# A change to a kernel

A Trainium2 kernel in Tile for eight cores. Each change is traced through the code before it is run; then its result is given, and at the end why.

## The inputs

From the reference program:

~~~python
kernel_name = 'mk_hybrid_d1_jaxref_r4_1b2991'
~~~

The reference program's inputs, by name, type and shape, before any split over the cores:

~~~text
L0_attn_a_x: bfloat16 [2, 1024, 1024]
L0_attn_a_w_attn: bfloat16 [3072, 1024]
L0_attn_a_w_proj: bfloat16 [1024, 1024]
L0_attn_a_adapter_wte: bfloat16 [10, 1024]
L0_attn_a_gating: bfloat16 [1]
L0_attn_b_Wqk_w: bfloat16 [256, 1024]
L0_attn_b_Wqk_b: bfloat16 [256]
L0_attn_b_Wv_w: bfloat16 [128, 1024]
L0_attn_b_Wv_b: bfloat16 [128]
L0_attn_b_Wo_w: bfloat16 [1024, 128]
L0_attn_b_Wo_b: bfloat16 [1024]
L0_ffn_W_base: bfloat16 [1024, 1024]
L0_ffn_b_base: bfloat16 [1024]
L0_ffn_W_router: bfloat16 [8, 1024]
L0_ffn_b_router: bfloat16 [8]
L0_ffn_lora_A: bfloat16 [8, 1024, 16]
L0_ffn_lora_B: bfloat16 [8, 16, 1024]
~~~

## The kernel

This version passes the check below.

~~~python
import numpy as np
from concourse import bass, mybir
from concourse.kernels.custom_comms.operand import DstId, remote_transfer
from concourse.libnrt import (
    PhysicalAddress,
    get_dma_mask_from_physical,
    logical_to_physical_core_id,
)
F32, BF, F16 = mybir.dt.float32, mybir.dt.bfloat16, mybir.dt.float16
AF = mybir.ActivationFunctionType
ALU = mybir.AluOpType
AX = mybir.AxisListType.X
POOL = mybir.EngineType.Pool
ARMS = 256
ALL = [list(range(8))]
def input_shard_spec():
    return {"L0_attn_a_x": ("core_a", None, None)}
def _phys(arm, rank):
    lg = arm.logical % 128
    return logical_to_physical_core_id(
        lg - lg % 8 + rank, arm.node_id_4 & 1, trn_type="TRN2"
    )
def _mask(src, dst, taken, want):
    free = get_dma_mask_from_physical(src, dst) & ~taken
    mine = [e for e in range(16) if free >> e & 1][:want]
    assert len(mine) == want, (src, dst, hex(free))
    return sum(1 << e for e in mine)
def _send(dst_phys, engines, sem, src, dst):
    pa = PhysicalAddress.from_phys(dst_phys)
    return remote_transfer(
        dst_ids=[DstId(rid=pa.rid, pnc=pa.pnc)],
        dma_engine_mask=engines,
        remote_sem=sem,
        src=src,
        dst=dst,
    )
def _consts():
    ident = np.eye(128, dtype=np.float32)
    rot = np.zeros((128, 128), np.float32)
    for m in range(128):
        if m % 32 < 16:
            rot[m + 16, m] = -1.0
        else:
            rot[m - 16, m] = 1.0
    theta = 1.0 / 10000.0 ** (np.arange(0, 32, 2, dtype=np.float32) / 32)
    ang = np.arange(1024, dtype=np.float32)[None, :] * theta[np.arange(128) % 16][:, None]
    blk = (np.arange(128)[:, None] // 32 == np.arange(128)[None, :] // 32)
    onesrow = np.zeros((128, 128), np.float32)
    onesrow[::32] = 1.0
    c16 = np.concatenate([ident, rot, blk.astype(np.float32), onesrow, np.cos(ang), np.sin(ang)], 1)
    inv = np.tile(1.0 / np.arange(1, 9, dtype=np.float32), (128, 1))
    c32 = np.concatenate([ident, np.ones((128, 128), np.float32), inv], 1)
    return c16.astype(np.float16), c32.astype(np.float32)
def kernel(tc, ins, outs):
    nc = tc.nc
    I = {k.replace("L0_", ""): v for k, v in ins.items()}
    out = outs[0]
    c16n, c32n = _consts()
    c16d = nc.inline_tensor(c16n, name="c16")
    c32d = nc.inline_tensor(c32n, name="c32")
    mm = nc.tensor.matmul
    V, S, G, P = nc.vector, nc.scalar, nc.gpsimd, nc.tensor
    pid = nc.partition_id()
    grp = pid % 4
    x = I["attn_a_x"]
    from contextlib import ExitStack
    with ExitStack() as es:
        sb = es.enter_context(tc.sbuf_pool(name="sb", bufs=1))
        ps = es.enter_context(tc.psum_pool(name="ps", bufs=1))
        es1 = ExitStack()
        s1 = es1.enter_context(tc.sbuf_pool(name="s1", bufs=1))
        wk = es1.enter_context(tc.sbuf_pool(name="wk1", bufs=2))
        def T(shape, dt, name):
            return sb.tile(shape, dt, name=name)
        def T1(shape, dt, name):
            return s1.tile(shape, dt, name=name)
        def W(shape, dt, tag, bufs=2):
            return wk.tile(shape, dt, name=tag, tag=tag, bufs=bufs)
        def PA(shape=(128, 512), dt=F32):
            return ps.tile(list(shape), dt, name="A", tag="A", bufs=4)
        def PS():
            return ps.tile([128, 1024], F32, name="S", tag="S", bufs=2)
        c16 = T([128, c16n.shape[1]], F16, "c16s")
        c32 = T([128, c32n.shape[1]], F32, "c32s")
        ident, rot = c16[:, 0:128], c16[:, 128:256]
        blk, onesr16 = c16[:, 256:384], c16[:, 384:512]
        cos, sin = c16[:, 512:1536], c16[:, 1536:2560]
        ident32, ones32, invk = c32[:, 0:128], c32[:, 128:256], c32[:, 256:264]
        xT = T1([128, 8, 1024], BF, "xT")
        waT = T1([128, 8, 768], BF, "waT")
        xn = [s1.tile([128, 1024], BF, name="xn", tag="xn", bufs=4) for _ in range(8)]
        wa = I["attn_a_w_attn"].rearrange("(s r) c -> s r c", s=3)
        xt_src = x[0]
        for t in range(8):
            S.dma_start(out=xn[t][:], in_=xt_src[t * 128:(t + 1) * 128, :])
        G.dma_start(out=c32[:], in_=c32d[:, :])
        G.dma_start(out=c16[:], in_=c16d[:, :])
        nc.sync.dma_start_transpose(out=xT[:, :, 0:512], in_=xt_src[0:512, :])
        for s in range(3):
            nc.sync.dma_start_transpose(
                out=waT[:, :, s * 256:(s + 1) * 256], in_=wa[s, bass.ds(grp * 256, 256), :]
            )
        nc.sync.dma_start_transpose(out=xT[:, :, 512:1024], in_=xt_src[512:1024, :])
        wte = T1([10, 1024], BF, "wte")
        wr = T([8, 1024], BF, "wr")
        G.dma_start(out=wte[:], in_=I["attn_a_adapter_wte"][:, :])
        G.dma_start(out=wr[:], in_=I["ffn_W_router"][:, :])
        gat = T([128, 1], BF, "gat")
        G.dma_start(out=gat[:], in_=I["attn_a_gating"][:].rearrange("(o n) -> o n", o=1).to_broadcast([128, 1]))
        wpT = sb.tile([128, 8, 1024], BF, name="wpT", tag="wpf")
        sb0 = sb
        wbT = T([128, 8, 1024], BF, "wbT")
        wqkr = T([128, 8, 256], BF, "wqkr")
        wvr = T([128, 8, 128], BF, "wvr")
        nc.sync.dma_start_transpose(out=wpT[:], in_=I["attn_a_w_proj"][:, :])
        nc.sync.dma_start_transpose(out=wbT[:], in_=I["ffn_W_base"][:, :])
        nc.sync.dma_start_transpose(out=wqkr[:], in_=I["attn_b_Wqk_w"][:, :])
        nc.sync.dma_start_transpose(out=wvr[:], in_=I["attn_b_Wv_w"][:, :])
        xo = T([128, 2, 1024], BF, "xo")
        nc.sync.dma_start(
            out=xo[:], in_=x[0, bass.ds(grp * 256, 256), :].rearrange("(t p) c -> p t c", p=128)
        )
        woN = T([128, 8, 128], BF, "woN")
        nc.sync.dma_start(out=woN[:], in_=I["attn_b_Wo_w"].rearrange("(t p) c -> p t c", p=128))
        lA = T([128, 8, 8, 16], BF, "lA")
        for c in range(8):
            nc.sync.dma_start(
                out=lA[:, c], in_=I["ffn_lora_A"][:, c * 128:(c + 1) * 128, :].rearrange("e p r -> p e r")
            )
        lB = T([128, 1024], BF, "lB")
        nc.sync.dma_start(out=lB[:], in_=I["ffn_lora_B"].rearrange("e r o -> (e r) o"))
        bb = T([128, 1024], BF, "bb")
        nc.sync.dma_start(out=bb[:], in_=I["ffn_b_base"].rearrange("(o n) -> o n", o=1).to_broadcast([128, 1024]))
        wob = T([128, 1024], BF, "wob")
        nc.sync.dma_start(out=wob[:], in_=I["attn_b_Wo_b"].rearrange("(o n) -> o n", o=1).to_broadcast([128, 1024]))
        brt = T([128, 8], BF, "brt")
        nc.sync.dma_start(out=brt[:], in_=I["ffn_b_router"].rearrange("(o n) -> o n", o=1).to_broadcast([128, 8]))
        bqk = T([1, 256], BF, "bqk")
        nc.sync.dma_start(out=bqk[:], in_=I["attn_b_Wqk_b"].rearrange("(o n) -> o n", o=1))
        bv = T([1, 128], BF, "bv")
        nc.sync.dma_start(out=bv[:], in_=I["attn_b_Wv_b"].rearrange("(o n) -> o n", o=1))
        identb = T([128, 128], BF, "identb")
        V.tensor_copy(identb[:], ident)
        onesrow = T([128, 128], BF, "onesrow")
        V.tensor_copy(onesrow[:], onesr16)
        oneb = T([128, 128], BF, "oneb")
        V.memset(oneb[:], 1.0)
        one1 = T([1, 256], BF, "one1")
        V.memset(one1[:], 1.0)
        neghalf = T([128, 8], F32, "neghalf")
        G.memset(neghalf[:], -0.5)
        mwide = T1([128, 1920], BF, "mwide")
        G.memset(mwide[:], 0.0)
        G.affine_select(
            mwide[:], mwide[:], pattern=[[-1, 1920]], compare_op=ALU.is_ge, fill=-1e30,
            base=896, channel_multiplier=1,
        )
        mv = T([128, 8, 2], F32, "mv")
        rstd = T([128, 8], F32, "rstd")
        veps = T([128, 8], F32, "veps")
        cosr = T1([128, 1024], F32, "cosr")
        sinr = T1([128, 1024], F32, "sinr")
        nm = T1([1, 1024], F16, "nm")
        wsr = T1([1, 768], F16, "wsr")
        def bn(src, dst):
            st = W([128, 2, 6], F32, "bnst", 4)
            V.bn_stats(st[:, 0, :], src[:, 0:512])
            V.bn_stats(st[:, 1, :], src[:, 512:1024])
            V.bn_aggr(dst, st[:].rearrange("p a b -> p (a b)"))
        def stats(h):
            for t in range(4 * h, 4 * h + 4):
                bn(xn[t][:], mv[:, t, :])
            sl = slice(4 * h, 4 * h + 4)
            V.tensor_scalar(veps[:, sl], mv[:, sl, 1], 1e-5, None, ALU.add)
            G.tensor_tensor(rstd[:, sl], veps[:, sl], neghalf[:, 0:4], ALU.pow)
            rb = PA()
            mr = PA()
            for u in range(4):
                t = 4 * h + u
                dg = W([128, 128], F32, "dg", 2)
                V.tensor_scalar(dg[:], ident32, rstd[:, t:t + 1], None, ALU.mult)
                mm(rb[:, u * 128:(u + 1) * 128], ones32, dg[:], start=True, stop=True)
                mm(mr[0:1, u * 128:(u + 1) * 128], mv[:, t, 0:1], ident32, start=True, stop=True)
            cs = slice(512 * h, 512 * h + 512)
            S.mul(nm[0:1, cs], mr[0:1, :], -1.0)
            V.tensor_tensor(cosr[:, cs], rb[:], cos[:, cs], ALU.mult)
            V.tensor_tensor(sinr[:, cs], rb[:], sin[:, cs], ALU.mult)
        qT = T1([128, 2, 1024], F16, "qT")
        kT = T1([128, 2, 1024], F16, "kT")
        vv = T1([128, 8, 256], F16, "vv")
        def qk(h, which, i):
            col = which * 256 + i * 128
            cs = slice(512 * h, 512 * h + 512)
            p = PA()
            for c in range(8):
                mm(p[:], waT[:, c, col:col + 128], xT[:, c, cs], start=(c == 0), stop=False)
            mm(p[:], wsr[0:1, col:col + 128], nm[0:1, cs], start=False, stop=True)
            qb = W([128, 512], F16, "qb")
            S.copy(qb[:], p[:])
            r = PA()
            mm(r[:], rot, qb[:], start=True, stop=True)
            t1 = W([128, 512], F16, "t1")
            V.tensor_tensor(t1[:], p[:], cosr[:, cs], ALU.mult)
            t2 = W([128, 512], F16, "t2")
            V.tensor_tensor(t2[:], r[:], sinr[:, cs], ALU.mult)
            dst = (qT, kT)[which]
            V.tensor_tensor(dst[:, i, cs], t1[:], t2[:], ALU.add)
        def vproj(t):
            p = PA()
            ts = slice(t * 128, t * 128 + 128)
            for c in range(8):
                mm(p[:, 0:256], xT[:, c, ts], waT[:, c, 512:768], start=(c == 0), stop=False)
            mm(p[:, 0:256], nm[0:1, ts], wsr[0:1, 512:768], start=False, stop=True)
            V.tensor_scalar(vv[:, t, :], p[:, 0:256], rstd[:, t:t + 1], None, ALU.mult)
        stats(0)
        for lo, n in ((0, 512), (512, 256)):
            p = PA()
            for c in range(8):
                mm(p[0:1, 0:n], oneb[:, 0:1], waT[:, c, lo:lo + n], start=(c == 0), stop=(c == 7))
            S.copy(wsr[0:1, lo:lo + n], p[0:1, 0:n])
        for t in range(4):
            vproj(t)
        for i in range(2):
            qk(0, 0, i)
            qk(0, 1, i)
        stats(1)
        for t in range(4, 8):
            vproj(t)
        for i in range(2):
            qk(1, 0, i)
            qk(1, 1, i)
        wteT = T1([128, 8, 128], BF, "wteT")
        G.memset(wteT[:], 0.0)
        wrT = T([128, 8, 8], BF, "wrT")
        p = PA((128, 1024), BF)
        for c in range(8):
            P.transpose(p[:, c * 16:c * 16 + 10], wte[:, c * 128:(c + 1) * 128], identb[0:10, 0:10])
            P.transpose(p[:, 256 + c * 8:256 + c * 8 + 8], wr[:, c * 128:(c + 1) * 128], identb[0:8, 0:8])
        pv = p[:, 0:128].rearrange("p (c n) -> p c n", c=8)
        for j in range(4):
            V.tensor_copy(wteT[:, :, 32 * j:32 * j + 10], pv[:, :, 0:10])
        V.tensor_copy(wrT[:], p[:, 256:320].rearrange("p (c n) -> p c n", c=8))
        akb = T([128, 2, 128], F16, "akb")
        avb = T([128, 2, 128], F16, "avb")
        for i in range(2):
            p = PA()
            for c in range(8):
                mm(p[:, 0:128], waT[:, c, 256 + i * 128:384 + i * 128], wteT[:, c, :], start=(c == 0), stop=(c == 7))
            V.tensor_tensor(akb[:, i, :], p[:, 0:128], blk, ALU.mult)
        p = PA()
        for c in range(8):
            mm(p[:, 0:256], wteT[:, c, :], waT[:, c, 512:768], start=(c == 0), stop=(c == 7))
        for i in range(2):
            V.tensor_tensor(avb[:, i, :], p[:, i * 128:(i + 1) * 128], blk, ALU.mult)
        ya = T1([128, 2, 1024], F16, "ya")
        for h in range(2):
            pa = W([128, 32, 32], F16, "pa", 1)
            G.memset(pa[:], 0.0)
            sa = PS()
            for u in range(4):
                q0 = (4 * h + u) * 128
                for i in range(2):
                    mm(sa[:, (u * 2 + i) * 128:(u * 2 + i + 1) * 128], qT[:, i, q0:q0 + 128], akb[:, i, :],
                       start=True, stop=True)
            sv = sa[:].rearrange("p (g n) -> p g n", n=32)[:, :, 0:10]
            mx = W([128, 32], F32, "amx", 1)
            V.tensor_reduce(mx[:], sv, AX, ALU.max)
            sx = W([128, 32, 10], F32, "asx", 1)
            V.tensor_tensor(sx[:], sv, mx[:].rearrange("p (g o) -> p g o", o=1).to_broadcast([128, 32, 10]), ALU.subtract)
            ex = W([128, 32, 10], F32, "aex", 1)
            S.activation(ex[:], sx[:], AF.Exp, scale=1.0 / 32.0)
            sm = W([128, 32], F32, "asm", 1)
            V.tensor_reduce(sm[:], ex[:], AX, ALU.add)
            rc = W([128, 32], F32, "arc", 1)
            V.reciprocal(rc[:], sm[:])
            rg = W([128, 32], F32, "arg", 1)
            V.tensor_scalar(rg[:], rc[:], gat[:, 0:1], None, ALU.mult)
            V.tensor_tensor(pa[:, :, 0:10], ex[:], rg[:].rearrange("p (g o) -> p g o", o=1).to_broadcast([128, 32, 10]), ALU.mult)
            pat = PA((128, 1024), F16)
            for u in range(4):
                for i in range(2):
                    g0 = (u * 2 + i) * 4
                    P.transpose(pat[:, i * 512 + u * 128:i * 512 + (u + 1) * 128],
                                pa[:, g0:g0 + 4, :].rearrange("p g n -> p (g n)"), ident)
            pas = W([128, 1024], F16, "pas", 1)
            V.tensor_copy(pas[:], pat[:])
            for i in range(2):
                p = PA()
                mm(p[:], avb[:, i, :], pas[:, i * 512:(i + 1) * 512], start=True, stop=True)
                S.copy(ya[:, i, h * 512:(h + 1) * 512], p[:])
        yT = T([128, 2, 1024], F16, "yT")
        yA = T([128, 8, 256], F16, "yA")
        kvA = T([128, 4, 1024], F16, "kvA")
        mxa = T1([128, 16, 4], F32, "mxa")
        mt = T1([128, 8, 128], BF, "mt")
        G.memset(mt[:], 0.0)
        mrow = T1([128, 2, 1024], BF, "mrow")
        def max_pass(i):
            for qt in range(8):
                L = (qt + 1) * 128
                for j in range(4):
                    r = slice(32 * j, 32 * j + 32)
                    s = PS()
                    for k0 in range(0, L, 512):
                        n = min(512, L - k0)
                        mm(s[:, k0:k0 + n], qT[r, i, qt * 128:qt * 128 + 128], kT[r, i, k0:k0 + n],
                           start=True, stop=True)
                    dm = W([128, 1024], BF, "dm", 2)
                    V.tensor_tensor_reduce(
                        dm[:, 0:L], s[:, 0:L], mwide[:, 896 - 128 * qt:896 - 128 * qt + L], 1.0, -1e30,
                        ALU.add, ALU.max, mxa[:, i * 8 + qt, j:j + 1],
                    )
            V.tensor_scalar(mt[:].rearrange("p t (j n) -> p t j n", n=32)[:, :, :, 0], mxa[:, i * 8:i * 8 + 8, :],
                            -1.0, None, ALU.mult)
            pt = PA((128, 1024), BF)
            for qt in range(8):
                P.transpose(pt[:, qt * 128:qt * 128 + 128], mt[:, qt, :], identb[:])
            V.tensor_copy(mrow[:, i, :], pt[:])
        def attn(i, Q):
            yp, dp = PA(), PA()
            nkb = 4 * Q + 4
            for kb in range(nkb):
                q0 = max(512 * Q, 128 * kb)
                w = 512 * (Q + 1) - q0
                o = q0 - 512 * Q
                ks = slice(kb * 128, kb * 128 + 128)
                pts = []
                for jj in range(2):
                    s = PS()
                    for j2 in range(2):
                        j = 2 * jj + j2
                        r = slice(32 * j, 32 * j + 32)
                        mm(s[:, j2 * 512:j2 * 512 + w], kT[r, i, ks], qT[r, i, q0:q0 + w], start=True, stop=False)
                        mm(s[:, j2 * 512:j2 * 512 + w], onesrow[r, :], mrow[r, i, q0:q0 + w], start=False, stop=True)
                    pt = W([128, 2, 512], BF, "pt", 4)
                    S.activation(pt[:, :, 0:w], s[:].rearrange("p (j q) -> p j q", j=2)[:, :, 0:w], AF.Exp,
                                 scale=float(32 ** -0.5))
                    if q0 == 128 * kb:
                        G.affine_select(pt[:, :, 0:128], pt[:, :, 0:128], pattern=[[0, 2], [1, 128]],
                                        compare_op=ALU.is_ge, fill=0.0, base=0, channel_multiplier=-1)
                    pts.append(pt)
                for lhs_ones, acc in ((False, yp), (True, dp)):
                    for j in range(4):
                        r = slice(32 * j, 32 * j + 32)
                        l = oneb[:, 0:32] if lhs_ones else vv[:, kb, i * 128 + 32 * j:i * 128 + 32 * j + 32]
                        mm(acc[r, o:512], l, pts[j // 2][:, j % 2, 0:w], start=(kb == 0), stop=(kb == nkb - 1))
            rc = W([128, 512], F32, "rc", 2)
            V.reciprocal(rc[:], dp[:])
            yn = W([128, 512], F32, "yn", 2)
            V.tensor_tensor(yn[:], yp[:], rc[:], ALU.mult)
            cs = slice(512 * Q, 512 * Q + 512)
            G.tensor_tensor(yT[:, i, cs], yn[:], ya[:, i, cs], ALU.add)
        ec = ExitStack()
        cc = ec.enter_context(tc.collective(replica_groups=ALL, shared_outs=[yA[:], kvA[:]], sems=3, alternate_barrier_sems=True))
        for i in range(2):
            max_pass(i)
            for Q in range(2):
                attn(i, Q)
                for arm in tc.SwitchCoreId([POOL], n=ARMS):
                    me = arm.logical % 8
                    g, ch = me % 4, me - me % 4
                    src = _phys(arm, me)
                    taken, tr = 0, []
                    for d in (2 * Q, 2 * Q + 1):
                        dst = _phys(arm, ch + d)
                        m = _mask(src, dst, taken, 8)
                        taken |= m
                        tr.append(_send(dst, m, cc.sems[i].sem, yT[:, i, d * 256:(d + 1) * 256], yA[:, 2 * g + i, :]))
                    cc.remote_dma_fused(tr)
        for i in range(2):
            cc.wait_inc(cc.sems[i], 32, acquire=[yA[:, k, :] for k in range(i, 8, 2)])
        es1.close()
        sb = es.enter_context(tc.sbuf_pool(name="s2", bufs=1, reuse_waits="tile"))
        wk = es.enter_context(tc.sbuf_pool(name="wk2", bufs=2, reuse_waits="tile"))
        woP = sb.tile([128, 8, 256], BF, name="woP", tag="x13")
        G.memset(woP[:], 0.0)
        G.tensor_copy(woP[:].rearrange("p t (h e) -> p t h e", e=32)[:, :, :, 0:16],
                      woN[:].rearrange("p t (h e) -> p t h e", e=16))
        woT = T([128, 2, 1024], BF, "woT")
        for i in range(2):
            p = PA((128, 1024), BF)
            for t in range(8):
                P.transpose(p[:, t * 128:(t + 1) * 128], woP[:, t, i * 128:(i + 1) * 128], identb[:])
            S.copy(woT[:, i, :], p[:])
        wq2 = T([128, 8, 8, 32], BF, "wq2")
        wk2 = T([128, 8, 8, 32], BF, "wk2")
        wv2 = T([128, 8, 8, 32], BF, "wv2")
        rawqk = wqkr[:].rearrange("p c (h e two) -> p (c h) e two", e=16, two=2)
        for n, w2 in enumerate((wq2, wk2)):
            G.memset(w2[:], 0.0)
            G.tensor_copy(w2[:].rearrange("p c h e -> p (c h) e")[:, :, 0:16], rawqk[:, :, :, n])
        G.memset(wv2[:], 0.0)
        G.tensor_copy(wv2[:].rearrange("p c h e -> p (c h) e")[:, :, 0:16],
                      wvr[:].rearrange("p c (h e) -> p (c h) e", e=16))
        bias2 = T([1, 3, 8, 32], BF, "bias2")
        G.memset(bias2[:], 0.0)
        for n in range(2):
            G.tensor_copy(bias2[0:1, n, :, 0:16], bqk[0:1, :].rearrange("p (h e two) -> p h e two", e=16, two=2)[:, :, :, n])
        G.tensor_copy(bias2[0:1, 2, :, 0:16], bv[0:1, :].rearrange("p (h e) -> p h e", e=16))
        x1 = sb.tile([128, 2, 1024], F32, name="x1", tag="x13")
        for t in range(2):
            p = PS()
            for n, c in enumerate((0, 2, 4, 6, 1, 3, 5, 7)):
                for o in range(2):
                    mm(p[:, o * 512:(o + 1) * 512], yA[:, c, t * 128:(t + 1) * 128], wpT[:, c, o * 512:(o + 1) * 512],
                       start=(n == 0), stop=(n == 7))
            for o in range(2):
                os_ = slice(o * 512, (o + 1) * 512)
                V.tensor_tensor(x1[:, t, os_], p[:, os_], xo[:, t, os_], ALU.add)
        def lnT(xt, t, hT):
            m2 = W([128, 2], F32, "m2", 2)
            bn(xt, m2[:])
            ve = W([128, 1], F32, "ve", 2)
            V.tensor_scalar(ve[:], m2[:, 1:2], 1e-5, None, ALU.add)
            rs = W([128, 1], F32, "rs", 2)
            G.tensor_tensor(rs[:], ve[:], neghalf[:, 0:1], ALU.pow)
            h = W([128, 1024], F16, "h", 2)
            V.tensor_scalar(h[:], xt, m2[:, 0:1], rs[:], ALU.subtract, ALU.mult)
            p = PA((128, 1024), F16)
            for c in range(8):
                P.transpose(p[:, c * 128:(c + 1) * 128], h[:, c * 128:(c + 1) * 128], ident)
            V.tensor_copy(hT[:, :, t * 128:(t + 1) * 128], p[:].rearrange("p (c n) -> p c n", c=8))
        def ffn(xin, xout, tag):
            hT = W([128, 8, 256], F16, "hT", 2)
            for t in range(2):
                xb = W([128, 1024], F32, "xb", 2)
                G.tensor_tensor(xb[:], xin[:, t, :], bb[:], ALU.add)
                lnT(xin[:, t, :], t, hT)
                ts = slice(t * 128, t * 128 + 128)
                lg = PA()
                for c in range(8):
                    mm(lg[:, 0:8], hT[:, c, ts], wrT[:, c, :], start=(c == 0), stop=(c == 7))
                z = W([128, 8], F32, "z", 2)
                V.tensor_tensor(z[:], lg[:, 0:8], brt[:], ALU.add)
                zs = W([128, 8], F32, "zs", 2)
                V.max(zs[:], z[:])
                cu = W([128, 8], F32, "cu", 2)
                V.tensor_tensor_scan(cu[:], ones32[:, 0:8], zs[:], 0.0, ALU.mult, ALU.add)
                tk = W([128, 8], F32, "tk", 2)
                V.scalar_tensor_tensor(tk[:], cu[:], -1.0, invk, ALU.add, ALU.mult)
                nt = W([128, 1], F32, "nt", 2)
                V.tensor_reduce(nt[:], tk[:], AX, ALU.max, negate=True)
                wx = W([128, 8, 16], F16, "wx", 2)
                V.tensor_scalar(wx[:], z[:].rearrange("p (e o) -> p e o", o=1).to_broadcast([128, 8, 16]), nt[:], 0.0,
                                ALU.add, ALU.max)
                hA = PA()
                mm(hA[:, 0:128], wx[:].rearrange("p e r -> p (e r)"), ident, start=True, stop=True)
                wxT = W([128, 128], F32, "wxT", 2)
                S.copy(wxT[:], hA[:, 0:128])
                hB = PA()
                for c in range(8):
                    mm(hB[:, 0:128], lA[:, c].rearrange("p e r -> p (e r)"), hT[:, c, ts], start=(c == 0), stop=(c == 7))
                hw = W([128, 128], F16, "hw", 2)
                V.tensor_tensor(hw[:], hB[:, 0:128], wxT[:], ALU.mult)
                p = PS()
                for o in range(2):
                    os_ = slice(o * 512, (o + 1) * 512)
                    for c in range(8):
                        mm(p[:, os_], hT[:, c, ts], wbT[:, c, os_], start=(c == 0), stop=False)
                    mm(p[:, os_], hw[:], lB[:, os_], start=False, stop=True)
                    V.tensor_tensor(xout[:, t, os_], p[:, os_], xb[:, os_], ALU.add)
        x2 = T([128, 2, 1024], F32, "x2")
        ffn(x1, x2, "f1")
        hT = W([128, 8, 256], F16, "hT", 2)
        x2b = [W([128, 1024], F32, "xb", 2) for _ in range(2)]
        for t in range(2):
            G.tensor_tensor(x2b[t][:], x2[:, t, :], wob[:], ALU.add)
            lnT(x2[:, t, :], t, hT)
        q2 = T([128, 2, 256], F16, "q2")
        kv = T([128, 1024], F16, "kv")
        for n, w2 in ((1, wk2), (0, wq2)):
            p = PA()
            for i in range(2):
                for c in range(8):
                    mm(p[:, i * 256:(i + 1) * 256], w2[:, c, 4 * i:4 * i + 4, :].rearrange("p h e -> p (h e)"), hT[:, c, :],
                       start=(c == 0), stop=False)
                mm(p[:, i * 256:(i + 1) * 256], bias2[0:1, n, 4 * i:4 * i + 4, :].rearrange("p h e -> p (h e)"), one1[0:1, :],
                   start=False, stop=True)
            dst = kv[:, 0:512] if n == 1 else q2[:].rearrange("p i q -> p (i q)")
            S.copy(dst, p[:])
        p = PA()
        for t in range(2):
            for c in range(8):
                mm(p[:, t * 256:(t + 1) * 256], hT[:, c, t * 128:(t + 1) * 128], wv2[:, c].rearrange("p h e -> p (h e)"),
                   start=(c == 0), stop=False)
            mm(p[:, t * 256:(t + 1) * 256], one1[0:1, 0:128], bias2[0:1, 2].rearrange("p h e -> p (h e)"),
               start=False, stop=True)
        V.tensor_copy(kv[:, 512:1024], p[:])
        for arm in tc.SwitchCoreId([POOL], n=ARMS):
            me = arm.logical % 8
            g, ch = me % 4, me - me % 4
            src = _phys(arm, me)
            taken, tr = 0, []
            for d in range(4):
                dst = _phys(arm, ch + d)
                m = _mask(src, dst, taken, 4)
                taken |= m
                tr.append(_send(dst, m, cc.sems[2].sem, kv[:, :], kvA[:, g, :]))
            cc.remote_dma_fused(tr)
        cc.wait_inc(cc.sems[2], 16, acquire=[kvA[:]])
        ec.close()
        mxb = T([128, 4, 4], F32, "mxb")
        mtb = T([128, 4, 128], BF, "mtb")
        G.memset(mtb[:], 0.0)
        mrb = T([128, 2, 256], BF, "mrb")
        y2 = T([128, 2, 256], F16, "y2")
        for i in range(2):
            for qt in range(2):
                for j in range(4):
                    r = slice(32 * j, 32 * j + 32)
                    s = PS()
                    for kk in range(4):
                        mm(s[:, kk * 256:(kk + 1) * 256], q2[r, i, qt * 128:qt * 128 + 128],
                           kvA[r, kk, i * 256:(i + 1) * 256], start=True, stop=True)
                    V.tensor_reduce(mxb[:, i * 2 + qt, j:j + 1], s[:], AX, ALU.max, negate=True)
            V.tensor_copy(mtb[:, 2 * i:2 * i + 2, :].rearrange("p t (j n) -> p t j n", n=32)[:, :, :, 0], mxb[:, 2 * i:2 * i + 2, :])
            pt = PA((128, 1024), BF)
            for qt in range(2):
                P.transpose(pt[:, qt * 128:qt * 128 + 128], mtb[:, 2 * i + qt, :], identb[:])
            V.tensor_copy(mrb[:, i, :], pt[:, 0:256])
        for i in range(2):
            yp, dp = PA(), PA()
            for kk in range(4):
                pts = []
                for jj in range(2):
                    s = PS()
                    for j2 in range(2):
                        j = 2 * jj + j2
                        r = slice(32 * j, 32 * j + 32)
                        for tt in range(2):
                            c0 = j2 * 512 + tt * 256
                            mm(s[:, c0:c0 + 256], kvA[r, kk, i * 256 + tt * 128:i * 256 + tt * 128 + 128], q2[r, i, :],
                               start=True, stop=False)
                            mm(s[:, c0:c0 + 256], onesrow[r, :], mrb[r, i, :], start=False, stop=True)
                    pt = W([128, 2, 512], BF, "pt", 4)
                    S.activation(pt[:].rearrange("p a b -> p (a b)"), s[:], AF.Exp)
                    pts.append(pt)
                for lhs_ones, acc in ((False, yp), (True, dp)):
                    for tt in range(2):
                        for j in range(4):
                            r = slice(32 * j, 32 * j + 32)
                            vo = 512 + tt * 256 + i * 128 + 32 * j
                            l = oneb[:, 0:32] if lhs_ones else kvA[:, kk, vo:vo + 32]
                            mm(acc[r, 0:256], l, pts[j // 2][:, j % 2, tt * 256:(tt + 1) * 256],
                               start=(kk == 0 and tt == 0), stop=(kk == 3 and tt == 1))
            rc = W([128, 512], F32, "rc", 2)
            V.reciprocal(rc[:, 0:256], dp[:, 0:256])
            V.scalar_tensor_tensor(y2[:, i, :], yp[:, 0:256], float(128 ** -0.5), rc[:, 0:256], ALU.mult, ALU.mult)
        x3 = sb.tile([128, 2, 1024], F32, name="x3", tag="x13")
        for t in range(2):
            p = PS()
            for i in range(2):
                for o in range(2):
                    mm(p[:, o * 512:(o + 1) * 512], y2[:, i, t * 128:(t + 1) * 128], woT[:, i, o * 512:(o + 1) * 512],
                       start=(i == 0), stop=(i == 1))
            for o in range(2):
                os_ = slice(o * 512, (o + 1) * 512)
                V.tensor_tensor(x3[:, t, os_], p[:, os_], x2b[t][:, os_], ALU.add)
        x4 = T([128, 2, 1024], BF, "x4")
        ffn(x3, x4, "f2")
        fin = [sb0.tile([128, 8, 1024], BF, name="fin0", tag="wpf"), T([128, 8, 1024], BF, "fin1")]
        ov = out.rearrange("b (g t p) c -> t (b g) p c", g=4, p=128)
        with tc.collective(replica_groups=ALL, shared_outs=[fin[0][:], fin[1][:]], sems=2, alternate_barrier_sems=True) as cc:
            for t in range(2):
                for arm in tc.SwitchCoreId([POOL], n=ARMS):
                    me = arm.logical % 8
                    src, dst = _phys(arm, me), _phys(arm, 0)
                    cc.remote_dma_fused([_send(dst, get_dma_mask_from_physical(src, dst), cc.sems[t].sem, x4[:, t, :], fin[t][:, me, :])])
            for arm in tc.SwitchCoreId([POOL], n=ARMS):
                me = arm.logical % 8
                if me == 0:
                    dst = _phys(arm, 0)
                    n = sum(bin(get_dma_mask_from_physical(_phys(arm, r), dst)).count("1") for r in range(8))
                    for t in range(2):
                        cc.wait_inc(cc.sems[t], n, acquire=[fin[t][:]])
        with tc.If(pid == 0):
            for t in range(2):
                for r in range(8):
                    eng = nc.sync if r % 2 == 0 else nc.scalar
                    eng.dma_start(out=ov[t, r], in_=fin[t][:, r, :])
~~~

## The check

Each version is built for the chip and then run in the instruction-level simulator with its race detector on. The run must end, and the outputs must be finite and agree with the reference within bounds. A version can fail by a data race, a semaphore race, a deadlock, NaN or inf, wrong values, a read of memory that it has not written, or a refusal by the build. The simulator fills memory that was never written with NaN and refuses most reads of bytes that still belong to an earlier tile. Tile gives a tile its slot at its first write; tiles of one tag take their slots in the order in which the code first writes them, while other ready work may be reordered; a deadlock over slots is found when the kernel is built. The race detector takes semaphore waits and drains, with what follows from them, as order. Queue order serves between TensorE's matmuls and transposes, except in the row-tile case below; on another engine it does not order a compute instruction's write after an earlier compute instruction's read, whatever the distance. It also counts as data races, when nothing orders them, two engines on one PSUM bank and 32-partition quadrant, reads included; two matmuls from different row tiles of one tiling mode into one bank and quadrant; and two Pool instructions in which different Q7 cores both read or both write the same 16 partitions, the cores being counted from each operand's start partition. A wait on an engine's compute instruction covers its earlier compute instructions. Most reads of SBUF or PSUM bytes last written under another tensor's name are refused, padding included.

## Change 1, to the kernel above

~~~diff
--- before.py
+++ after.py
@@ -12,6 +12,7 @@
 AX = mybir.AxisListType.X
 POOL = mybir.EngineType.Pool
 ARMS = 256
+THRESH = 115200.0
 ALL = [list(range(8))]
 def input_shard_spec():
     return {"L0_attn_a_x": ("core_a", None, None)}
@@ -80,27 +81,28 @@
             return ps.tile(list(shape), dt, name="A", tag="A", bufs=4)
         def PS():
             return ps.tile([128, 1024], F32, name="S", tag="S", bufs=2)
-        c16 = T([128, c16n.shape[1]], F16, "c16s")
+        c16 = T([128, 512], F16, "c16s")
+        cs16 = T1([128, 2048], F16, "cs16")
         c32 = T([128, c32n.shape[1]], F32, "c32s")
         ident, rot = c16[:, 0:128], c16[:, 128:256]
         blk, onesr16 = c16[:, 256:384], c16[:, 384:512]
-        cos, sin = c16[:, 512:1536], c16[:, 1536:2560]
+        cos, sin = cs16[:, 0:1024], cs16[:, 1024:2048]
         ident32, ones32, invk = c32[:, 0:128], c32[:, 128:256], c32[:, 256:264]
-        xT = T1([128, 8, 1024], BF, "xT")
+        hTa = T1([128, 8, 1024], F16, "hTa")
         waT = T1([128, 8, 768], BF, "waT")
-        xn = [s1.tile([128, 1024], BF, name="xn", tag="xn", bufs=4) for _ in range(8)]
+        wan = T1([128, 3, 2, 1024], BF, "wan")
+        xn = [T1([128, 1024], BF, f"xn{t}") for t in range(8)]
         wa = I["attn_a_w_attn"].rearrange("(s r) c -> s r c", s=3)
         xt_src = x[0]
-        for t in range(8):
-            S.dma_start(out=xn[t][:], in_=xt_src[t * 128:(t + 1) * 128, :])
+        G.dma_start(out=c16[:], in_=c16d[:, 0:512])
+        for t in range(4):
+            nc.sync.dma_start(out=xn[t][:], in_=xt_src[t * 128:(t + 1) * 128, :])
+        for s in (1, 0, 2):
+            S.dma_start(out=wan[:, s], in_=wa[s, bass.ds(grp * 256, 256), :].rearrange("(t p) c -> p t c", p=128))
+        G.dma_start(out=cs16[:], in_=c16d[:, 512:2560])
+        for t in range(4, 8):
+            nc.sync.dma_start(out=xn[t][:], in_=xt_src[t * 128:(t + 1) * 128, :])
         G.dma_start(out=c32[:], in_=c32d[:, :])
-        G.dma_start(out=c16[:], in_=c16d[:, :])
-        nc.sync.dma_start_transpose(out=xT[:, :, 0:512], in_=xt_src[0:512, :])
-        for s in range(3):
-            nc.sync.dma_start_transpose(
-                out=waT[:, :, s * 256:(s + 1) * 256], in_=wa[s, bass.ds(grp * 256, 256), :]
-            )
-        nc.sync.dma_start_transpose(out=xT[:, :, 512:1024], in_=xt_src[512:1024, :])
         wte = T1([10, 1024], BF, "wte")
         wr = T([8, 1024], BF, "wr")
         G.dma_start(out=wte[:], in_=I["attn_a_adapter_wte"][:, :])
@@ -145,6 +147,8 @@
         V.tensor_copy(onesrow[:], onesr16)
         oneb = T([128, 128], BF, "oneb")
         V.memset(oneb[:], 1.0)
+        blk4 = T1([128, 32], BF, "blk4")
+        V.tensor_copy(blk4[:], blk[:, 0:128:4])
         one1 = T([1, 256], BF, "one1")
         V.memset(one1[:], 1.0)
         neghalf = T([128, 8], F32, "neghalf")
@@ -155,80 +159,73 @@
             mwide[:], mwide[:], pattern=[[-1, 1920]], compare_op=ALU.is_ge, fill=-1e30,
             base=896, channel_multiplier=1,
         )
-        mv = T([128, 8, 2], F32, "mv")
-        rstd = T([128, 8], F32, "rstd")
-        veps = T([128, 8], F32, "veps")
-        cosr = T1([128, 1024], F32, "cosr")
-        sinr = T1([128, 1024], F32, "sinr")
-        nm = T1([1, 1024], F16, "nm")
-        wsr = T1([1, 768], F16, "wsr")
         def bn(src, dst):
             st = W([128, 2, 6], F32, "bnst", 4)
             V.bn_stats(st[:, 0, :], src[:, 0:512])
             V.bn_stats(st[:, 1, :], src[:, 512:1024])
             V.bn_aggr(dst, st[:].rearrange("p a b -> p (a b)"))
-        def stats(h):
-            for t in range(4 * h, 4 * h + 4):
-                bn(xn[t][:], mv[:, t, :])
-            sl = slice(4 * h, 4 * h + 4)
-            V.tensor_scalar(veps[:, sl], mv[:, sl, 1], 1e-5, None, ALU.add)
-            G.tensor_tensor(rstd[:, sl], veps[:, sl], neghalf[:, 0:4], ALU.pow)
-            rb = PA()
-            mr = PA()
-            for u in range(4):
-                t = 4 * h + u
-                dg = W([128, 128], F32, "dg", 2)
-                V.tensor_scalar(dg[:], ident32, rstd[:, t:t + 1], None, ALU.mult)
-                mm(rb[:, u * 128:(u + 1) * 128], ones32, dg[:], start=True, stop=True)
-                mm(mr[0:1, u * 128:(u + 1) * 128], mv[:, t, 0:1], ident32, start=True, stop=True)
-            cs = slice(512 * h, 512 * h + 512)
-            S.mul(nm[0:1, cs], mr[0:1, :], -1.0)
-            V.tensor_tensor(cosr[:, cs], rb[:], cos[:, cs], ALU.mult)
-            V.tensor_tensor(sinr[:, cs], rb[:], sin[:, cs], ALU.mult)
+        def xtile(t, evac):
+            mv = W([128, 2], F32, "mv1", 4)
+            bn(xn[t][:], mv[:])
+            ve = W([128, 1], F32, "ve1", 4)
+            V.tensor_scalar(ve[:], mv[:, 1:2], 1e-5, None, ALU.add)
+            rs = W([128, 1], F32, "rs1", 4)
+            G.tensor_tensor(rs[:], ve[:], neghalf[:, 0:1], ALU.pow)
+            hh = W([128, 1024], F16, "hh", 2)
+            V.tensor_scalar(hh[:], xn[t][:], mv[:, 0:1], rs[:], ALU.subtract, ALU.mult)
+            p = PA((128, 1024), F16)
+            for c in range(8):
+                P.transpose(p[:, c * 128:(c + 1) * 128], hh[:, c * 128:(c + 1) * 128], ident)
+            evac(hTa[:, :, t * 128:(t + 1) * 128], p[:].rearrange("p (c n) -> p c n", c=8))
+        def wtile(s, t, evac):
+            p = PA((128, 1024), BF)
+            for c in range(8):
+                P.transpose(p[:, c * 128:(c + 1) * 128], wan[:, s, t, c * 128:(c + 1) * 128], identb[:])
+            col = s * 256 + t * 128
+            evac(waT[:, :, col:col + 128], p[:].rearrange("p (c n) -> p c n", c=8))
         qT = T1([128, 2, 1024], F16, "qT")
         kT = T1([128, 2, 1024], F16, "kT")
         vv = T1([128, 8, 256], F16, "vv")
         def qk(h, which, i):
             col = which * 256 + i * 128
             cs = slice(512 * h, 512 * h + 512)
-            p = PA()
+            pr = PS()
+            p, r = pr[:, 0:512], pr[:, 512:1024]
             for c in range(8):
-                mm(p[:], waT[:, c, col:col + 128], xT[:, c, cs], start=(c == 0), stop=False)
-            mm(p[:], wsr[0:1, col:col + 128], nm[0:1, cs], start=False, stop=True)
+                mm(p, waT[:, c, col:col + 128], hTa[:, c, cs], start=(c == 0), stop=(c == 7))
             qb = W([128, 512], F16, "qb")
-            S.copy(qb[:], p[:])
-            r = PA()
-            mm(r[:], rot, qb[:], start=True, stop=True)
+            S.copy(qb[:], p)
+            mm(r, rot, qb[:], start=True, stop=True)
             t1 = W([128, 512], F16, "t1")
-            V.tensor_tensor(t1[:], p[:], cosr[:, cs], ALU.mult)
+            V.tensor_tensor(t1[:], qb[:], cos[:, cs], ALU.mult)
             t2 = W([128, 512], F16, "t2")
-            V.tensor_tensor(t2[:], r[:], sinr[:, cs], ALU.mult)
+            V.tensor_tensor(t2[:], r, sin[:, cs], ALU.mult)
             dst = (qT, kT)[which]
             V.tensor_tensor(dst[:, i, cs], t1[:], t2[:], ALU.add)
         def vproj(t):
             p = PA()
             ts = slice(t * 128, t * 128 + 128)
             for c in range(8):
-                mm(p[:, 0:256], xT[:, c, ts], waT[:, c, 512:768], start=(c == 0), stop=False)
-            mm(p[:, 0:256], nm[0:1, ts], wsr[0:1, 512:768], start=False, stop=True)
-            V.tensor_scalar(vv[:, t, :], p[:, 0:256], rstd[:, t:t + 1], None, ALU.mult)
-        stats(0)
-        for lo, n in ((0, 512), (512, 256)):
-            p = PA()
-            for c in range(8):
-                mm(p[0:1, 0:n], oneb[:, 0:1], waT[:, c, lo:lo + n], start=(c == 0), stop=(c == 7))
-            S.copy(wsr[0:1, lo:lo + n], p[0:1, 0:n])
-        for t in range(4):
-            vproj(t)
-        for i in range(2):
-            qk(0, 0, i)
-            qk(0, 1, i)
-        stats(1)
-        for t in range(4, 8):
-            vproj(t)
-        for i in range(2):
-            qk(1, 0, i)
-            qk(1, 1, i)
+                mm(p[:, 0:256], hTa[:, c, ts], waT[:, c, 512:768], start=(c == 0), stop=(c == 7))
+            V.tensor_copy(vv[:, t, :], p[:, 0:256])
+        for t in range(2):
+            xtile(t, S.copy)
+        wtile(1, 0, S.copy)
+        wtile(0, 0, S.copy)
+        xtile(2, S.copy)
+        wtile(1, 1, S.copy)
+        wtile(0, 1, S.copy)
+        xtile(3, S.copy)
+        wtile(2, 0, V.tensor_copy)
+        wtile(2, 1, V.tensor_copy)
+        def qkv(h):
+            for i in range(2):
+                qk(h, 1, i)
+                qk(h, 0, i)
+                if i == 0:
+                    for t in range(4 * h, 4 * h + 4):
+                        vproj(t)
+        qkv(0)
         wteT = T1([128, 8, 128], BF, "wteT")
         G.memset(wteT[:], 0.0)
         wrT = T([128, 8, 8], BF, "wrT")
@@ -253,7 +250,7 @@
         for i in range(2):
             V.tensor_tensor(avb[:, i, :], p[:, i * 128:(i + 1) * 128], blk, ALU.mult)
         ya = T1([128, 2, 1024], F16, "ya")
-        for h in range(2):
+        def adapter(h):
             pa = W([128, 32, 32], F16, "pa", 1)
             G.memset(pa[:], 0.0)
             sa = PS()
@@ -288,7 +285,7 @@
                 p = PA()
                 mm(p[:], avb[:, i, :], pas[:, i * 512:(i + 1) * 512], start=True, stop=True)
                 S.copy(ya[:, i, h * 512:(h + 1) * 512], p[:])
-        yT = T([128, 2, 1024], F16, "yT")
+        yT = T([128, 4, 2, 256], F16, "yT")
         yA = T([128, 8, 256], F16, "yA")
         kvA = T([128, 4, 1024], F16, "kvA")
         mxa = T1([128, 16, 4], F32, "mxa")
@@ -349,26 +346,100 @@
             yn = W([128, 512], F32, "yn", 2)
             V.tensor_tensor(yn[:], yp[:], rc[:], ALU.mult)
             cs = slice(512 * Q, 512 * Q + 512)
-            G.tensor_tensor(yT[:, i, cs], yn[:], ya[:, i, cs], ALU.add)
+            G.tensor_tensor(yT[:, 2 * Q:2 * Q + 2, i, :], yn[:].rearrange("p (d q) -> p d q", d=2),
+                            ya[:, i, cs].rearrange("p (d q) -> p d q", d=2), ALU.add)
+        def attn_fast(i, Q):
+            nkb = 4 * Q + 4
+            accs = [PA(), PA()]
+            todo = []
+            def av(kb, jj, pt, o, w):
+                acc = accs[jj]
+                for ones in (False, True):
+                    for j2 in range(2):
+                        pos = 2 * (jj ^ ones) + j2
+                        vc = i * 128 + 64 * jj + 32 * j2
+                        l = oneb[:, 0:32] if ones else vv[:, kb, vc:vc + 32]
+                        mm(acc[32 * pos:32 * pos + 32, o:512], l, pt[:, j2, 0:w], start=(kb == 0), stop=(kb == nkb - 1))
+            for kb in range(nkb):
+                q0 = max(512 * Q, 128 * kb)
+                w = 512 * (Q + 1) - q0
+                for jj in range(2):
+                    s = PS()
+                    for j2 in range(2):
+                        r = slice(64 * jj + 32 * j2, 64 * jj + 32 * j2 + 32)
+                        mm(s[:, j2 * 512:j2 * 512 + w], kT[r, i, kb * 128:kb * 128 + 128], qT[r, i, q0:q0 + w],
+                           start=True, stop=True)
+                    pt = W([128, 2, 512], BF, "pt", 4)
+                    S.activation(pt[:, :, 0:w], s[:].rearrange("p (j q) -> p j q", j=2)[:, :, 0:w], AF.Exp,
+                                 scale=float(32 ** -0.5))
+                    if q0 == 128 * kb:
+                        G.affine_select(pt[:, :, 0:128], pt[:, :, 0:128], pattern=[[0, 2], [1, 128]],
+                                        compare_op=ALU.is_ge, fill=0.0, base=0, channel_multiplier=-1)
+                    todo.append((kb, jj, pt, q0 - 512 * Q, w))
+                    if len(todo) > 1:
+                        av(*todo.pop(0))
+            while todo:
+                av(*todo.pop(0))
+            rc = W([128, 512], F32, "rc", 2)
+            yn = W([128, 512], F32, "yn", 2)
+            for jj in range(2):
+                sl = slice(64 * jj, 64 * jj + 64)
+                dl = slice(64 - 64 * jj, 128 - 64 * jj)
+                V.reciprocal(rc[sl, :], accs[jj][dl, :])
+                V.tensor_tensor(yn[sl, :], accs[jj][sl, :], rc[sl, :], ALU.mult)
+            cs = slice(512 * Q, 512 * Q + 512)
+            G.tensor_tensor(yT[:, 2 * Q:2 * Q + 2, i, :], yn[:].rearrange("p (d q) -> p d q", d=2),
+                            ya[:, i, cs].rearrange("p (d q) -> p d q", d=2), ALU.add)
         ec = ExitStack()
-        cc = ec.enter_context(tc.collective(replica_groups=ALL, shared_outs=[yA[:], kvA[:]], sems=3, alternate_barrier_sems=True))
+        cc = ec.enter_context(tc.collective(replica_groups=ALL, shared_outs=[yA[:], kvA[:]], sems=2, alternate_barrier_sems=True))
+        adapter(0)
         for i in range(2):
-            max_pass(i)
-            for Q in range(2):
-                attn(i, Q)
-                for arm in tc.SwitchCoreId([POOL], n=ARMS):
-                    me = arm.logical % 8
-                    g, ch = me % 4, me - me % 4
-                    src = _phys(arm, me)
-                    taken, tr = 0, []
-                    for d in (2 * Q, 2 * Q + 1):
-                        dst = _phys(arm, ch + d)
-                        m = _mask(src, dst, taken, 8)
-                        taken |= m
-                        tr.append(_send(dst, m, cc.sems[i].sem, yT[:, i, d * 256:(d + 1) * 256], yA[:, 2 * g + i, :]))
-                    cc.remote_dma_fused(tr)
+            attn_fast(i, 0)
+        for t in range(4, 8):
+            xtile(t, V.tensor_copy)
+        qkv(1)
+        adapter(1)
+        nmx = W([128, 2], F32, "nmx", 1)
+        for h in range(2):
+            p = PA()
+            cs = slice(512 * h, 512 * h + 512)
+            for n, (m, i) in enumerate(((qT, 0), (qT, 1), (kT, 0), (kT, 1))):
+                sq = W([128, 512], BF, "sq", 2)
+                G.tensor_tensor(sq[:], m[:, i, cs], m[:, i, cs], ALU.mult)
+                mm(p[32 * n:32 * n + 32, :], blk4[:], sq[:], start=True, stop=True)
+            V.tensor_reduce(nmx[:, h:h + 1], p[:], AX, ALU.max)
+        nm1 = W([128, 1], F32, "nm1", 1)
+        V.tensor_tensor(nm1[:], nmx[:, 0:1], nmx[:, 1:2], ALU.max)
+        p = PA()
+        mm(p[0:1, 0:128], nm1[:], ident32, start=True, stop=True)
+        nr = W([1, 128], F32, "nr", 1)
+        V.tensor_copy(nr[:], p[0:1, 0:128])
+        npr = W([1, 64], F32, "npr", 1)
+        V.tensor_tensor(npr[:], nr[:, 0:64], nr[:, 64:128], ALU.mult)
+        nx = W([1, 1], F32, "nx", 1)
+        V.tensor_reduce(nx[:], npr[:], AX, ALU.max)
+        okf = T1([1, 1], mybir.dt.int32, "okf")
+        V.tensor_scalar(okf[:], nx[:], THRESH, None, ALU.is_le)
         for i in range(2):
-            cc.wait_inc(cc.sems[i], 32, acquire=[yA[:, k, :] for k in range(i, 8, 2)])
+            attn_fast(i, 1)
+        ok = nc.values_load(okf[:], min_val=0, max_val=1)
+        with tc.If(ok == 0):
+            for i in range(2):
+                max_pass(i)
+                for Q in range(2):
+                    attn(i, Q)
+        for arm in tc.SwitchCoreId([POOL], n=ARMS):
+            me = arm.logical % 8
+            g, ch = me % 4, me - me % 4
+            src = _phys(arm, me)
+            taken, tr = 0, []
+            for d in range(4):
+                dst = _phys(arm, ch + d)
+                m = _mask(src, dst, taken, 4)
+                taken |= m
+                tr.append(_send(dst, m, cc.sems[0].sem, yT[:, d], yA[:, 2 * g:2 * g + 2, :]))
+            cc.remote_dma_fused(tr)
+        cc.wait_inc(cc.sems[0], 16, acquire=[yA[:]])
         es1.close()
         sb = es.enter_context(tc.sbuf_pool(name="s2", bufs=1, reuse_waits="tile"))
         wk = es.enter_context(tc.sbuf_pool(name="wk2", bufs=2, reuse_waits="tile"))
@@ -495,9 +566,9 @@
                 dst = _phys(arm, ch + d)
                 m = _mask(src, dst, taken, 4)
                 taken |= m
-                tr.append(_send(dst, m, cc.sems[2].sem, kv[:, :], kvA[:, g, :]))
+                tr.append(_send(dst, m, cc.sems[1].sem, kv[:, :], kvA[:, g, :]))
             cc.remote_dma_fused(tr)
-        cc.wait_inc(cc.sems[2], 16, acquire=[kvA[:]])
+        cc.wait_inc(cc.sems[1], 16, acquire=[kvA[:]])
         ec.close()
         mxb = T([128, 4, 4], F32, "mxb")
         mtb = T([128, 4, 128], BF, "mtb")
~~~

### Trace

1. The hunks in order:
   - The constant `THRESH`.
   - `c16` cut to 512 columns, with cos and sin moved to `cs16`. `hTa`, `wan` and eight separate `xn` tiles are added. Two kinds of transposing DMA (x and w_attn) are removed, and plain loads go on sync, scalar and Pool.
   - `blk4`, a strided copy of `blk`.
   - `stats` and the mean/rstd folding give way to `xtile` and `wtile`. `qk` moves to a tag "S" tile, and `vproj` loses its correction.
   - The adapter becomes a function, and `yT` becomes [128,4,2,256].
   - `attn_fast`, a norm test, `values_load` and a `tc.If` around the old passes. One send replaces four, with `sems=2`.
   - The kv exchange moves to `sems[1]`.

2. Constants. `c16n` has 4*128+2*1024 = 2560 columns. `c16d[:, 0:512]` fills `c16`, and `c16d[:, 512:2560]` is 2048 columns for `cs16`. `cos` is 0:1024 and `sin` 1024:2048. ident, rot, blk and onesr16 all lie below 512, so every slice is written.

3. SBUF space, in bytes per partition, padded to 32.
   - Pool sb: c16 1024, c32 1056, wr 2048, gat 32, wpT and wbT 32768, wqkr 4096, wvr 2048, xo 4096, woN, lA, lB, bb and wob 10240, brt 32, bqk 512, bv 256, identb, onesrow and oneb 768, one1 512, neghalf 32, wrT 128, akb and avb 1024, yT 4096, yA 4096, kvA 8192. Sum 77056.
   - Pool s1: cs16 4096, hTa 16384, waT 12288, wan 12288, xn 16384, wte 2048, blk4 64, mwide 3840, qT, kT and vv 12288, wteT 2048, ya 4096, mxa 256, mt 2048, mrow 4096, okf 32. Sum 92256.
   - Pool wk1: bnst 256, mv1, ve1 and rs1 384, hh 4096, qb, t1 and t2 6144, pa 2048, the six adapter temporaries 128+1280+1280+128+128+128 = 3072, pas 2048, dm 4096, pt 8192, rc and yn 8192, nmx 32, sq 2048, nm1 32, nr 512, npr 256, nx 32. Sum 41440.
   - Total 210752, against the 208 KiB = 212992 that the Trainium skill's SBUF page gives as usable. Slack is 2240. It fits, though that figure is stated only approximately, so a refusal stays a small risk. After `es1.close()` the second pools start from 77056 and have ample room.

4. PSUM space: "A" is 4 banks, and "S" is 2 tiles of 2 banks, 8 in all, unchanged. In `qk`, `p = pr[:, 0:512]` is the first bank and `r` the second. The rot matmul into r can therefore run while S or V reads p. `t1` now reads `qb`, which S.copy wrote from p: the same value in fp16.

5. Layouts of the hand-made transposes. `wan[p,s,t,c]` holds row grp*256+t*128+p of section s. `wtile` puts chunk c transposed at `waT[:, c, s*256+t*128 ...]`, which is what the transposing DMA gave. Calls cover (1,0),(0,0),(1,1),(0,1),(2,0),(2,1): all 768 columns, before `qkv(0)`. Each output matches its input dtype: F16 with `ident`, BF with `identb`. Eight blocks of 128 two-byte elements fill exactly one 2 KiB bank, and nothing accumulates there.

6. LayerNorm: `(x - mean) * rs` with both pointer scalars F32, then projection. Before, the mean was removed by a rank-one term and rstd folded into cos, sin and v. Algebraically the two are equal. `neghalf[:, 0:1]` is written by its memset. bf16 weights against fp16 activations are both 16-bit operands, with fp32 accumulation.

7. Order of data. `attn_fast(i,0)` has nkb=4, so it needs kT, qT and vv for tokens 0..511 and `ya` columns 0..511. `qkv(0)` with vproj 0..3 and `adapter(0)` supply them. `attn_fast(i,1)` has kb 0..7 and follows `qkv(1)` and `adapter(1)`.

8. Do the accumulators of `attn_fast` clear each other? jj=0: v at pos 0,1 and ones at `2*(0^1)+j2` = 2,3 of accs[0]. jj=1: v at 2,3 and ones at 0,1 of accs[1]. Each quadrant of each bank holds one group. First trip Q=0, kb=0: o=0, w=512, start=True over all columns. Middle, Q=1, kb=5: q0=640, w=384, o=128, columns 128..511 added. Last, kb=7: q0=896, w=128, o=384, stop. The has_written bits of the Trainium skill's PSUM page are cleared once per quadrant, at kb=0. No clash.

9. Row tiles: scores use r = 64jj+32j2, and j2=0 and 1 go to the two banks of `s`. One row tile per bank; reuse of the slot comes after the exp has read it. The `av` matmuls use all 128 rows, so their four column tiles share a row tile. No collision between row tiles.

10. Final normalisation. jj=0: `rc[0:64]` from accs[0][64:128], the ones rows for heads 0,1. jj=1: `rc[64:128]` from accs[1][0:64], heads 2,3. Head order in ones and v agrees. Each product has one PSUM input and one SBUF input, which satisfies the one-PSUM-input rule. Both halves of `yn` are written before Pool reads it. Input and output start in different quadrants; the skill's Vector page describes such an instruction as merely held by start-quadrant changes, not forbidden.

11. Slots: `todo` holds at most two `pt` tiles against bufs=4. `s` is free after exp. The two accs plus ring use of "A" never need a fifth live tile. No cycle appears.

12. Exp without max. `blk4` column c sums head block c//8. p rows 0..63 are q norms (i=0,1), and 64..127 are k norms in matching order. `nr[:, 0:64]*nr[:, 64:128]` pairs the same head, and max over both h covers all tokens. At 115200, |q||k| is 339.4, times 32^-0.5 gives 60; e^60 is near 1e26, safe in bf16 and fp32. Masked future scores obey the same bound before affine_select. Larger norms would go to the fallback, which overwrites yT; but exp there could already have reached inf. Whether that occurs depends on the drawn inputs, which are not printed. With normalised x and ordinarily scaled weights the product is far smaller.

13. The flag: `okf` int32 gets 1 or 0 from is_le, then `values_load` and `ok == 0`. Inside the If, `mt` and `mwide` are written outside and `mrow` and `mxa` only inside. Nothing after the If reads what only it writes; `yT` is complete from attn_fast. The details of `values_load` are not printed.

14. yT indices: `yT[:, 2Q:2Q+2, i, :]` takes [128,2,256], and `yn` as (d q), d=2, gives 256 each. Send `yT[:, d]` is [128,2,256] into `yA[:, 2g:2g+2, :]`. Row 2g+i is as before, matching `wpT[:, c]`.

15. Semaphores. Before: each receiver got four senders times 8 = 32 per sem. Now `_mask(..., 4)` four times uses 16 distinct engines per sender. Each receiver gets 4*4 = 16 on sems[0], and the wait is 16. kv uses sems[1] with 16. No shared semaphore between the two exchanges, and `sems=2` covers both indices. The same four-way mask already serves the kv send over the same pairs.

16. Pool neighbours: the new G compute instructions (pow, sq, yT add, the affine_select of `attn_fast`) all start at partition 0, so each core stays on its own 16 partitions. Removed names rstd, veps, cosr, sinr, nm, wsr and xT have no later use, and mv is bound anew inside `xtile`.

17. No step found a failure. The riskiest new access is the crossed ones-row read, `V.reciprocal(rc[sl, :], accs[jj][dl, :])`, closed by `pos = 2 * (jj ^ ones) + j2`. Left over are the 2240-byte slack, unbounded exp under unseen inputs, and the register-load and If handling. The forecast is a pass.

Verdict before the run: it passes the check (chance of passing: 77 in 100).

### Result

The version passed the check.

## Why change 1 passed

A near version was refused by the build:

~~~text
AssertionError: expected contiguous dims after the partition dim: ap=[[2048, 128], [1024, 2], [1, 256]]
~~~

From that version to this one:

~~~diff
--- before.py
+++ after.py
@@ -149,5 +149,5 @@
         V.memset(oneb[:], 1.0)
         blk4 = T1([128, 32], BF, "blk4")
-        V.tensor_copy(blk4[:], blk[:].rearrange("p (j n) -> p n j", n=32)[:, 0:8].rearrange("p n j -> p (n j)") if False else blk[:, 0:128:4])
+        V.tensor_copy(blk4[:], blk[:, 0:128:4])
         one1 = T([1, 256], BF, "one1")
         V.memset(one1[:], 1.0)
@@ -286,5 +286,5 @@
                 mm(p[:], avb[:, i, :], pas[:, i * 512:(i + 1) * 512], start=True, stop=True)
                 S.copy(ya[:, i, h * 512:(h + 1) * 512], p[:])
-        yT = T([128, 2, 1024], F16, "yT")
+        yT = T([128, 4, 2, 256], F16, "yT")
         yA = T([128, 8, 256], F16, "yA")
         kvA = T([128, 4, 1024], F16, "kvA")
@@ -347,5 +347,6 @@
             V.tensor_tensor(yn[:], yp[:], rc[:], ALU.mult)
             cs = slice(512 * Q, 512 * Q + 512)
-            G.tensor_tensor(yT[:, i, cs], yn[:], ya[:, i, cs], ALU.add)
+            G.tensor_tensor(yT[:, 2 * Q:2 * Q + 2, i, :], yn[:].rearrange("p (d q) -> p d q", d=2),
+                            ya[:, i, cs].rearrange("p (d q) -> p d q", d=2), ALU.add)
         def attn_fast(i, Q):
             nkb = 4 * Q + 4
@@ -388,5 +389,6 @@
                 V.tensor_tensor(yn[sl, :], accs[jj][sl, :], rc[sl, :], ALU.mult)
             cs = slice(512 * Q, 512 * Q + 512)
-            G.tensor_tensor(yT[:, i, cs], yn[:], ya[:, i, cs], ALU.add)
+            G.tensor_tensor(yT[:, 2 * Q:2 * Q + 2, i, :], yn[:].rearrange("p (d q) -> p d q", d=2),
+                            ya[:, i, cs].rearrange("p (d q) -> p d q", d=2), ALU.add)
         ec = ExitStack()
         cc = ec.enter_context(tc.collective(replica_groups=ALL, shared_outs=[yA[:], kvA[:]], sems=2, alternate_barrier_sems=True))
@@ -436,5 +438,5 @@
                 m = _mask(src, dst, taken, 4)
                 taken |= m
-                tr.append(_send(dst, m, cc.sems[0].sem, yT[:, :, d * 256:(d + 1) * 256], yA[:, 2 * g:2 * g + 2, :]))
+                tr.append(_send(dst, m, cc.sems[0].sem, yT[:, d], yA[:, 2 * g:2 * g + 2, :]))
             cc.remote_dma_fused(tr)
         cc.wait_inc(cc.sems[0], 16, acquire=[yA[:]])
~~~

The riskiest place is the merged exchange. The kernel before the change sent one head group at a time, `yT[:, i, d * 256:(d + 1) * 256]`, which is one run of 256 elements per partition. The new send carries both groups at once. `yT = T([128, 4, 2, 256], F16, "yT")` with `yT[:, d]` makes them 2*256 = 512 adjacent elements, and `yA[:, 2 * g:2 * g + 2, :]` is also 512 adjacent.

The near version kept `yT` as [128, 2, 1024] and sent `yT[:, :, d * 256:(d + 1) * 256]`. Its pattern is a row of 2048 elements over 128 partitions, then step 1024 count 2, then step 1 count 256: exactly the message's `[[2048, 128], [1024, 2], [1, 256]]`. The rule, contiguous dims after the partition dim, comes from the message. That it is applied to the remote send's source is read from this match.

The two Pool additions follow the new layout: `yT[:, 2 * Q:2 * Q + 2, i, :]` with `d=2` puts query column 512Q+256d'+q at block 2Q+d'. The wait also holds: four senders times 4 engines is 16, as in `cc.wait_inc(cc.sems[0], 16, acquire=[yA[:]])`.

On a chip. No chip run of this version is shown, and a pass in the simulator leaves that open.

The trace in hindsight. The forecast was right. One sentence of step 4 is false, without effect on the verdict: the rot matmul into `r` cannot run while S or V reads `p`. It reads `qb`, which `S.copy(qb[:], p)` must first finish writing, and V no longer reads `p` at all. Steps 14 and 15 come closest to deciding it: the indices and the count of 16 are right, and step 3's sum recounts to 77056 + 92256 + 41440 = 210752. Step 14 never asks whether the send's source is contiguous, the property that the build enforces, so step 17 names another access as riskiest. The run settles the 2240-byte slack, the crossed reads and the `values_load` build. For the drawn inputs it also settles the unbounded exp, which step 12 left to a guess about "ordinarily scaled weights". Whether the fallback branch ran is not shown.

To carry over. When several remote sends are merged into one, write out the source and destination access patterns and check that everything after the partition dim is one contiguous run; if it is not, see whether the tile's layout and its writers were changed together.
